# A change to a kernel

A Trainium2 kernel in Tile. Each change is traced through the code before it is run; then its result is given, and at the end why.

## The inputs

From the reference program:

~~~python
kernel_name = 'mk_prb_d1_jaxref_r8_60bc6a'
_drawn_inputs = setup_inputs
def setup_inputs(seed: int=0):
    np.random.seed(seed)
    _w = jnp.asarray
    def _L0_attn_setup():
        import jax, jax.numpy as jnp
        import numpy as np
        H = 16
        D = 128
        key = jax.random.key(seed)
        k1, k2, k3 = jax.random.split(key, 3)
        B, S, dim = (2, 256, 256)
        x = jax.random.normal(k1, (B, S, dim), dtype=jnp.float32)
        Wqkv = jax.random.normal(k2, ((H + 2 * H) * D, dim), dtype=jnp.float32) * 0.02
        Wout = jax.random.normal(k3, (dim, H * D), dtype=jnp.float32) * 0.02
        return {'x': x, 'Wqkv': Wqkv, 'Wout': Wout}
    _L0_attn_in = _L0_attn_setup()
    def _L0_ffn_setup():
        import jax, jax.numpy as jnp
        import numpy as np
        EPS = 1e-08
        def _quantize(w):
            gamma = jnp.mean(jnp.abs(w))
            return jnp.clip(jnp.round(w / (gamma + EPS)), -1.0, 1.0)
        def _bitlinear(x, w):
            return jnp.matmul(x, _quantize(w).T)
        key = jax.random.key(seed)
        k1, k2, k3, k4 = jax.random.split(key, 4)
        d, h = (256, 704)
        x = jax.random.normal(k1, (4, 256, d), dtype=jnp.float32)
        w1 = jax.random.normal(k2, (h, d), dtype=jnp.float32)
        w2 = jax.random.normal(k3, (h, d), dtype=jnp.float32)
        w3 = jax.random.normal(k4, (d, h), dtype=jnp.float32)
        return {'x': x, 'w1': w1, 'w2': w2, 'w3': w3}
    _L0_ffn_in = _L0_ffn_setup()
    _d = {'L0_attn_x': _L0_attn_in['x'], 'L0_attn_Wqkv': _L0_attn_in['Wqkv'], 'L0_attn_Wout': _L0_attn_in['Wout'], 'L0_ffn_w1': _L0_ffn_in['w1'], 'L0_ffn_w2': _L0_ffn_in['w2'], 'L0_ffn_w3': _L0_ffn_in['w3']}
    _x0 = _d['L0_attn_x']
    _d['L0_attn_x'] = jax.random.normal(jax.random.fold_in(jax.random.key(seed), 1), (1, 2048, 256), dtype=_x0.dtype)
    del _x0
    return _d
def setup_inputs(seed=0):
    import zlib
    import numpy as np
    out = dict(_drawn_inputs(seed))
    spreads = {}
    factors = {'L0_attn_Wqkv': 8.0, 'L0_attn_Wout': 8.0}
    for name, (base, spread) in spreads.items():
        noise = np.random.default_rng([zlib.crc32(name.encode()), seed]).standard_normal(out[name].shape)
        drawn = base * np.exp(spread * noise) if base else spread * noise
        out[name] = jnp.asarray(drawn.astype(out[name].dtype))
    for name, factor in factors.items():
        out[name] = (out[name] * factor).astype(out[name].dtype)
    return out
~~~

## The kernel

This version passes the check below.

~~~python
from contextlib import ExitStack
import concourse.bass as bass
import concourse.tile as tile
from concourse import mybir
from concourse.masks import make_identity
from concourse._compat import with_exitstack
F32 = mybir.dt.float32
AF = mybir.ActivationFunctionType
ALU = mybir.AluOpType
AX = mybir.AxisListType
LN_EPS = 1e-05
Q_EPS = 1e-08
@with_exitstack
def layernorm_attention_bitffn_kernel(
    ctx: ExitStack,
    tc: tile.TileContext,
    x: bass.AP,
    wqkvT: bass.AP,
    woutT: bass.AP,
    w1T: bass.AP,
    w2T: bass.AP,
    w3T: bass.AP,
    out: bass.AP,
):
    nc = tc.nc
    P = 128
    S, DM = x.shape
    FF = w1T.shape[1]
    D = P
    HD = woutT.shape[0]
    H = HD // D
    KC = DM // P
    QB = 512
    NB = S // QB
    TB = QB // P
    NKT = S // P
    KQ = NKT // TB
    HALF = S // 2
    FC = -(-FF // P)
    G = 2
    SCALE = D ** -0.5
    LEAD = TB + 2
    const = ctx.enter_context(tc.tile_pool(name="const", bufs=1))
    wpool = ctx.enter_context(tc.tile_pool(name="wpool", bufs=1))
    kvpool = ctx.enter_context(tc.tile_pool(name="kvpool", bufs=2))
    small = ctx.enter_context(tc.tile_pool(name="small", bufs=4))
    ps_s = ctx.enter_context(tc.tile_pool(name="ps_s", bufs=3, space=bass.MemoryType.PSUM))
    ps_av = ctx.enter_context(tc.tile_pool(name="ps_av", bufs=1, space=bass.MemoryType.PSUM))
    ps_m = ctx.enter_context(tc.tile_pool(name="ps_m", bufs=1, space=bass.MemoryType.PSUM))
    ident = const.tile([P, P], F32, tag="ident", name="ident")
    make_identity(nc, ident)
    ys = [const.tile([P, TB, DM], F32, tag=f"y{c}", name=f"y{c}") for c in range(NB)]
    xnT = const.tile([P, KC, S], F32, tag="xnT", name="xnT")
    for c in range(NB):
        nc.sync.dma_start(
            ys[c], x[c * QB : (c + 1) * QB, :].rearrange("(t p) d -> p t d", p=P)
        )
    weights = {}
    lead_in = True
    def load_weights(g: int, what: str):
        if what == "o":
            w = wpool.tile([P, G, DM], F32, tag="wo", name=f"wo{g}", bufs=2)
            src = woutT[g * G * D : (g + 1) * G * D, :].rearrange("(h p) e -> p h e", p=P)
        else:
            w = wpool.tile([P, KC, G * D], F32, tag=f"w{what}", name=f"w{what}{g}")
            lo = "qkv".index(what) * HD + g * G * D
            src = wqkvT[:, lo : lo + G * D].rearrange("(c p) e -> p c e", p=P)
        nc.sync.dma_start(w, src)
        weights[g, what] = w
    banks = []
    def bank(shape, name: str):
        pool, tag = ((ps_m, "m"), (ps_av, "av"))[len(banks) % 2] if lead_in else (ps_m, "m")
        banks.append(name)
        return pool.tile(shape, F32, tag=tag, name=name)
    kTs, qTs, vs = {}, {}, {}
    xnT_k = xnT.rearrange("p d (k j r) -> p d j k r", j=P // 32, r=32)
    def k_piece(h: int, c: int):
        if c == 0:
            kTs[h] = kvpool.tile([P, S], F32, tag="kT", name=f"kT{h}")
        w = weights[h // G, "k"]
        pm = bank([P, QB], f"pk{h}_{c}")
        for d in range(KC):
            nc.tensor.matmul(
                pm, w[:, d, bass.ts(h % G, D)], xnT_k[:, d, c],
                start=(d == 0), stop=(d == KC - 1),
            )
        nc.scalar.copy(kTs[h][:, bass.ts(c, QB)], pm)
    def q_piece(h: int, c: int):
        w = weights[h // G, "q"]
        pm = bank([P, QB], f"pq{h}_{c}")
        for d in range(KC):
            nc.tensor.matmul(
                pm, w[:, d, bass.ts(h % G, D)], xnT[:, d, bass.ts(c, QB)],
                start=(d == 0), stop=(d == KC - 1),
            )
        qT = kvpool.tile([P, QB], F32, tag="qT", name=f"qT{h}_{c}", bufs=NB + 1)
        nc.scalar.activation(qT, pm, AF.Copy, scale=SCALE)
        qTs[h, c] = qT
    NV = NKT // 2
    def v_piece(g: int, i: int):
        w = weights[g, "v"]
        pm = bank([P, 2, G * D], f"pv{g}_{i}")
        for j in range(2):
            for d in range(KC):
                nc.tensor.matmul(
                    pm[:, j, :], xnT[:, d, bass.ts(2 * i + j, P)], w[:, d, :],
                    start=(d == 0), stop=(d == KC - 1),
                )
        v = kvpool.tile([P, 2, G * D], F32, tag="v", name=f"v{g}_{i}", bufs=2 * NV)
        nc.scalar.copy(v, pm)
        vs[g, i] = v
    with tc.tile_pool(name="ffn", bufs=2) as fp, tc.tile_pool(name="ffw", bufs=1) as fw:
        w1s = fw.tile([P, KC, FF], F32, tag="w1", name="w1s")
        w2s = fw.tile([P, KC, FF], F32, tag="w2", name="w2s")
        w3s = fw.tile([P, FC, DM], F32, tag="w3", name="w3s")
        whole = FF // P
        rest = FF - whole * P
        for what in "vkqo":
            load_weights(0, what)
        nc.sync.dma_start(w1s, w1T.rearrange("(c p) f -> p c f", p=P))
        nc.sync.dma_start(w2s, w2T.rearrange("(c p) f -> p c f", p=P))
        if rest:
            nc.gpsimd.memset(w3s[:, whole, :], 0.0)
        nc.sync.dma_start(
            w3s[:, :whole, :], w3T[: whole * P, :].rearrange("(c p) e -> p c e", p=P)
        )
        if rest:
            nc.sync.dma_start(w3s[:rest, whole, :], w3T[whole * P :, :])
        for c in range(NB):
            y = ys[c]
            mv = small.tile([P, TB, 2], F32, tag="mv", name=f"mv{c}")
            for t in range(TB):
                st = small.tile([P, 6], F32, tag="st", name=f"st{c}_{t}")
                nc.vector.bn_stats(st, y[:, t, :])
                nc.vector.bn_aggr(mv[:, t, :], st)
            ve = small.tile([P, TB], F32, tag="ve", name=f"ve{c}")
            nc.vector.tensor_scalar(ve, mv[:, :, 1], LN_EPS, None, ALU.add)
            sd = small.tile([P, TB], F32, tag="sd", name=f"sd{c}")
            nc.scalar.activation(sd, ve, AF.Sqrt)
            r0 = small.tile([P, TB], F32, tag="r0", name=f"r0{c}")
            nc.vector.reciprocal(r0, sd)
            e0 = small.tile([P, TB], F32, tag="e0", name=f"e0{c}")
            nc.vector.tensor_tensor(e0, r0, r0, ALU.mult)
            nc.vector.tensor_tensor(e0, e0, ve, ALU.mult)
            nc.vector.tensor_scalar(e0, e0, -0.5, 1.5, ALU.mult, ALU.add)
            rstd = small.tile([P, TB], F32, tag="rstd", name=f"rstd{c}")
            nc.vector.tensor_tensor(rstd, r0, e0, ALU.mult)
            xn = fp.tile([P, TB, DM], F32, tag="xn", name=f"xn{c}")
            for t in range(TB):
                nc.vector.tensor_scalar(
                    xn[:, t, :], y[:, t, :], mv[:, t, 0:1], rstd[:, t : t + 1],
                    ALU.subtract, ALU.mult,
                )
            for d in range(KC):
                pt = ps_s.tile([P, 2, QB], F32, tag="s", name=f"pxn{c}_{d}")
                for t in range(TB):
                    nc.tensor.transpose(pt[:, 0, bass.ts(t, P)], xn[:, t, bass.ts(d, P)], ident)
                nc.scalar.copy(xnT[:, d, bass.ts(c, QB)], pt[:, 0])
        asum = fw.tile([P, 3], F32, tag="asum", name="asum")
        for i, w in enumerate((w1s, w2s, w3s)):
            nc.vector.tensor_reduce(
                asum[:, i : i + 1], w.rearrange("p c f -> p (c f)"), AX.X, ALU.add,
                apply_absolute_value=True,
            )
        ones = fw.tile([P, P], F32, tag="ones", name="ones")
        nc.gpsimd.memset(ones, 1.0)
        pg = ps_m.tile([P, QB], F32, tag="m", name="pg")
        nc.tensor.matmul(pg[:, :3], ones, asum, start=True, stop=True)
        pos = fw.tile([P, 3], F32, tag="pos", name="pos")
        neg = fw.tile([P, 3], F32, tag="neg", name="neg")
        nc.vector.tensor_scalar(
            pos, pg[:, :3], 0.5 / (FF * DM), 0.5 * Q_EPS, ALU.mult, ALU.add
        )
        nc.vector.tensor_scalar(neg, pos, -1.0, None, ALU.mult)
        for i, w in enumerate((w1s, w2s, w3s)):
            wf = w.rearrange("p c f -> p (c f)")
            low = fp.tile([P, FC * DM], F32, tag="low", name=f"low{i}", bufs=1)
            lo = low[:, : wf.shape[1]]
            nc.vector.tensor_scalar(lo, wf, neg[:, i : i + 1], None, ALU.is_lt)
            nc.vector.scalar_tensor_tensor(
                wf, wf, pos[:, i : i + 1], lo, ALU.is_gt, ALU.subtract
            )
        for c in range(NB):
            k_piece(0, c)
        q_piece(0, 0)
        for c in range(NB):
            hid = fp.tile([P, FC, QB], F32, tag="hid", name=f"hid{c}")
            for f in range(FC):
                m = min(P, FF - f * P)
                ph = ps_s.tile([P, 2, QB], F32, tag="s", name=f"ph{c}_{f}")
                for j, w in enumerate((w1s, w2s)):
                    for d in range(KC):
                        nc.tensor.matmul(
                            ph[:m, j, :], w[:, d, f * P : f * P + m], xnT[:, d, bass.ts(c, QB)],
                            start=(d == 0), stop=(d == KC - 1),
                        )
                sg = fp.tile([P, QB], F32, tag="sg", name=f"sg{c}_{f}")
                nc.scalar.activation(sg[:m], ph[:m, 0, :], AF.Sigmoid)
                nc.vector.tensor_tensor(hid[:m, f, :], sg[:m], ph[:m, 1, :], ALU.mult)
            for u in range(TB // 2):
                po = (ps_m, ps_av)[u % 2].tile(
                    [P, 2, DM], F32, tag=("m", "av")[u % 2], name=f"pf{c}_{u}"
                )
                for j in range(2):
                    t = 2 * u + j
                    for f in range(FC):
                        m = min(P, FF - f * P)
                        nc.tensor.matmul(
                            po[:, j, :], hid[:m, f, bass.ts(t, P)], w3s[:m, f, :],
                            start=(f == 0), stop=(f == FC - 1),
                        )
                nc.vector.tensor_tensor(
                    ys[c][:, 2 * u : 2 * u + 2, :], po, ys[c][:, 2 * u : 2 * u + 2, :], ALU.add
                )
    ppool = ctx.enter_context(tc.tile_pool(name="ppool", bufs=2))
    apool = ctx.enter_context(tc.tile_pool(name="apool", bufs=2))
    NQ = P // 32
    SP_DMAS = 10
    blocks = [(h, b) for h in range(H) for b in range(NB)]
    sums, rinvs, oTs, parts, pTs, avs = {}, {}, {}, {}, {}, {}
    def scores(v: int):
        n, t = divmod(v, TB)
        h, b = blocks[n]
        halves, ps = [], []
        mx = small.tile([P, 2], F32, tag="mx", name=f"mx{v}")
        for i in range(2):
            s = ps_s.tile([P, HALF], F32, tag="s", name=f"s{v}_{i}")
            for j in range(HALF // QB):
                nc.tensor.matmul(
                    s[:, bass.ts(j, QB)], qTs[h, b][:, bass.ts(t, P)],
                    kTs[h][:, i * HALF + j * QB : i * HALF + (j + 1) * QB],
                    start=True, stop=True,
                )
            nc.vector.tensor_reduce(mx[:, i : i + 1], s, AX.X, ALU.max)
            halves.append(s)
        nm = small.tile([P, 1], F32, tag="nm", name=f"nm{v}")
        nc.vector.tensor_reduce(nm, mx, AX.X, ALU.max, negate=True)
        if t == 0:
            sums[n] = small.tile([P, TB, 2], F32, tag="sum", name=f"sum{n}")
        part = ppool.tile([P, NQ, S // NQ], F32, tag="part", name=f"part{v}", bufs=3)
        for i, s in enumerate(halves):
            p = ppool.tile([P, HALF], F32, tag="p", name=f"p{v}_{i}", bufs=3)
            nc.scalar.activation(
                p, s, AF.Exp, bias=nm, accum_out=sums[n][:, t, i : i + 1],
            )
            ps.append(p)
        parts[v] = ps, part
    def exchanged(v: int):
        ps, part = parts[v]
        for j in range(NQ):
            for g in range(NQ):
                (nc.scalar if NQ * j + g >= SP_DMAS else nc.sync).dma_start(
                    part[bass.ts(j, 32), g, :],
                    ps[j // 2][bass.ts(g, 32), bass.ts(j % 2, S // NQ)],
                )
    def inverses(n: int):
        ri = small.tile([P, TB], F32, tag="ri", name=f"ri{n}")
        nc.vector.tensor_tensor(ri, sums[n][:, :, 0], sums[n][:, :, 1], ALU.add)
        nc.vector.reciprocal(ri, ri)
        rinvs[n] = ri
    def transposed(v: int):
        n, t = divmod(v, TB)
        if t == 0:
            pTs[n] = apool.tile([P, TB, NQ, S // NQ], F32, tag="pT", name=f"pT{n}")
        part = parts.pop(v)[1]
        for g in range(0, NQ, 2):
            nc.vector.transpose(pTs[n][:, t, g : g + 2], part[:, g : g + 2])
    def weighted(n: int, k: int):
        h, b = blocks[n]
        if k == 0:
            avs[n] = ps_av.tile([P, QB], F32, tag="av", name=f"av{n}")
        nc.tensor.matmul(
            avs[n], vs[h // G, k // 2][:, k % 2, bass.ts(h % G, D)],
            pTs[n].rearrange("p t g (k q) -> p (t g) k q", q=32)[:, :, k, :],
            start=(k == 0), stop=(k == NKT - 1),
        )
        if k == NKT - 1:
            oT = apool.tile([P, QB], F32, tag="oT", name=f"oT{n}", bufs=1)
            nc.scalar.copy(oT, avs.pop(n))
            oTs[n] = oT
    def projected(n: int, u: int):
        h, b = blocks[n]
        pm = ps_m.tile([P, 2, DM], F32, tag="m", name=f"po{n}_{u}")
        for j in range(2):
            nc.tensor.matmul(
                pm[:, j, :], oTs[n][:, bass.ts(2 * u + j, P)], weights[h // G, "o"][:, h % G, :],
                start=True, stop=True,
            )
        for j in range(2):
            t = 2 * u + j
            nc.vector.scalar_tensor_tensor(
                ys[b][:, t, :], pm[:, j, :], rinvs[n][:, t : t + 1], ys[b][:, t, :],
                ALU.mult, ALU.add,
            )
        if u == TB // 2 - 1 and h == H - 1:
            nc.sync.dma_start(
                out[b * QB : (b + 1) * QB, :].rearrange("(t p) d -> p t d", p=P), ys[b]
            )
    NBK = len(blocks)
    GB = G * NB
    before = {1: [("q", 1)], 2: [("v", 2)], 5: [("v", 7)]}
    after = {
        0: [("v", 0)], 1: [("v", 1)], 2: [("v", 3), ("v", 4)], 3: [("v", 5), ("v", 6)],
        4: [("q", 2)], 5: [("q", 3)],
    }
    def first_pieces(todo):
        for what, i in todo:
            (q_piece if what == "q" else v_piece)(0, i)
    warm = small.tile([P, 1], F32, tag="warm", name="warm")
    with tc.manual_schedule():
        nc.scalar.activation(warm, ident[:, 0:1], AF.Exp)
        for u in range(-LEAD, NBK * TB):
            n, t = divmod(u, TB)
            v = u + LEAD
            lead_in = u < 0
            if lead_in:
                first_pieces(before.get(v, ()))
            if v < NBK * TB:
                scores(v)
                h, b = blocks[v // TB]
            if lead_in:
                first_pieces(after[v])
                if v == LEAD - 1 and H > G:
                    load_weights(1, "v")
            elif t == 0:
                if n // GB + 1 < H // G:
                    v_piece(n // GB + 1, n % GB)
            elif t == 1:
                if n:
                    inverses(n - 1)
                    projected(n - 1, 0)
                if n % GB == GB - 1 and n // GB + 2 < H // G:
                    load_weights(n // GB + 2, "v")
            elif t == 2:
                if n % GB == 1 and n // GB + 1 < H // G:
                    load_weights(n // GB + 1, "o")
            if v < NBK * TB and h + 1 < H:
                if v % TB == 0:
                    k_piece(h + 1, b)
                elif v % TB == 1:
                    q_piece(h + 1, b)
                if h % G == 0 and b == NB - 1 and h // G + 1 < H // G:
                    if v % TB == 2:
                        load_weights(h // G + 1, "k")
                    elif v % TB == 3:
                        load_weights(h // G + 1, "q")
            if v < NBK * TB:
                exchanged(v)
            if u >= 0:
                for k in range(t * KQ, (t + 1) * KQ):
                    weighted(n, k)
            if v > 1 and v - 2 < NBK * TB:
                transposed(v - 2)
            if u >= 0 and t == 1 and n:
                projected(n - 1, 1)
        inverses(NBK - 1)
        for u in range(TB // 2):
            projected(NBK - 1, u)
def kernel(**inputs):
    import numpy as _np
    import concourse.bacc as _bacc
    import concourse.tile as _tile
    from concourse import mybir as _mybir
    from concourse.bass_utils import run_bass_kernel_spmd as _run
    x = _np.asarray(inputs["L0_attn_x"])
    laid = {
        "x": x.reshape(x.shape[1:]),
        "wqkvT": _np.asarray(inputs["L0_attn_Wqkv"]).T,
        "woutT": _np.asarray(inputs["L0_attn_Wout"]).T,
        "w1T": _np.asarray(inputs["L0_ffn_w1"]).T,
        "w2T": _np.asarray(inputs["L0_ffn_w2"]).T,
        "w3T": _np.asarray(inputs["L0_ffn_w3"]).T,
    }
    nc = _bacc.Bacc("TRN2", target_bir_lowering=False, num_devices=1)
    arrays, args = {}, []
    for name, a in laid.items():
        a = _np.ascontiguousarray(a)
        arrays[f"in_{name}_dram"] = a
        args.append(
            nc.dram_tensor(
                f"in_{name}_dram", a.shape, _mybir.dt.from_np(a.dtype), kind="ExternalInput"
            ).ap()
        )
    args.append(
        nc.dram_tensor(
            "out_0_dram", laid["x"].shape, _mybir.dt.from_np(x.dtype), kind="ExternalOutput"
        ).ap()
    )
    with _tile.TileContext(nc) as tc:
        layernorm_attention_bitffn_kernel(tc, *args)
    r = _run(nc, [arrays], core_ids=[0])
    return r.results[0]["out_0_dram"].reshape(x.shape)
~~~

## The check

Each version is built for the chip and then run in the instruction-level simulator with its race detector on. The run must end, and the outputs must be finite and agree with the reference within bounds. A version can fail by a data race, a semaphore race, a deadlock, NaN or inf, wrong values, a read of memory that it has not written, or a refusal by the build. The simulator fills memory that was never written with NaN and refuses most reads of bytes that still belong to an earlier tile. Tile gives a tile its slot at its first write; tiles of one tag take their slots in the order in which the code first writes them, while other ready work may be reordered; a deadlock over slots is found when the kernel is built. The race detector takes semaphore waits and drains, with what follows from them, as order. Queue order serves between TensorE's matmuls and transposes, except in the row-tile case below; on another engine it does not order a compute instruction's write after an earlier compute instruction's read, whatever the distance. It also counts as data races, when nothing orders them, two engines on one PSUM bank and 32-partition quadrant, reads included; two matmuls from different row tiles of one tiling mode into one bank and quadrant; and two Pool instructions in which different Q7 cores both read or both write the same 16 partitions, the cores being counted from each operand's start partition. A wait on an engine's compute instruction covers its earlier compute instructions. Most reads of SBUF or PSUM bytes last written under another tensor's name are refused, padding included.

## Change 1, to the kernel above

~~~diff
--- before.py
+++ after.py
@@ -5,6 +5,7 @@
 from concourse.masks import make_identity
 from concourse._compat import with_exitstack
 F32 = mybir.dt.float32
+F32R = mybir.dt.float32r
 AF = mybir.ActivationFunctionType
 ALU = mybir.AluOpType
 AX = mybir.AxisListType
@@ -51,10 +52,6 @@
     make_identity(nc, ident)
     ys = [const.tile([P, TB, DM], F32, tag=f"y{c}", name=f"y{c}") for c in range(NB)]
     xnT = const.tile([P, KC, S], F32, tag="xnT", name="xnT")
-    for c in range(NB):
-        nc.sync.dma_start(
-            ys[c], x[c * QB : (c + 1) * QB, :].rearrange("(t p) d -> p t d", p=P)
-        )
     weights = {}
     lead_in = True
     def load_weights(g: int, what: str):
@@ -109,113 +106,185 @@
         v = kvpool.tile([P, 2, G * D], F32, tag="v", name=f"v{g}_{i}", bufs=2 * NV)
         nc.scalar.copy(v, pm)
         vs[g, i] = v
-    with tc.tile_pool(name="ffn", bufs=2) as fp, tc.tile_pool(name="ffw", bufs=1) as fw:
-        w1s = fw.tile([P, KC, FF], F32, tag="w1", name="w1s")
-        w2s = fw.tile([P, KC, FF], F32, tag="w2", name="w2s")
-        w3s = fw.tile([P, FC, DM], F32, tag="w3", name="w3s")
+    ppool = ctx.enter_context(tc.tile_pool(name="ppool", bufs=2))
+    front = ExitStack()
+    fw = front.enter_context(tc.tile_pool(name="ffw", bufs=1))
+    def loads(fraw):
+        def load_x(c: int, lo: int, hi: int, queue):
+            queue.dma_start(
+                ys[c][:, lo:hi],
+                x[c * QB + lo * P : c * QB + hi * P, :].rearrange("(t p) d -> p t d", p=P),
+            )
+        load_x(0, 0, 1, nc.sync)
+        load_x(0, 1, 2, nc.scalar)
+        load_x(0, 2, TB, nc.sync)
+        load_x(1, 0, TB, nc.scalar)
+        for what in "qv":
+            load_weights(0, what)
+        load_x(2, 0, TB, nc.sync)
+        load_x(3, 0, TB, nc.sync)
+        raw = []
+        for i, (src, cols) in enumerate(((w1T, FF), (w2T, FF))):
+            w = fraw.tile([P, KC, FF], F32, tag=f"w{i}", name=f"w{i}s")
+            nc.sync.dma_start(w, src.rearrange("(c p) f -> p c f", p=P))
+            raw.append(w)
+        w = fraw.tile([P, FC, DM], F32, tag="w2", name="w2s")
         whole = FF // P
         rest = FF - whole * P
-        for what in "vkqo":
-            load_weights(0, what)
-        nc.sync.dma_start(w1s, w1T.rearrange("(c p) f -> p c f", p=P))
-        nc.sync.dma_start(w2s, w2T.rearrange("(c p) f -> p c f", p=P))
         if rest:
-            nc.gpsimd.memset(w3s[:, whole, :], 0.0)
+            nc.gpsimd.memset(w[:, whole, :], 0.0)
         nc.sync.dma_start(
-            w3s[:, :whole, :], w3T[: whole * P, :].rearrange("(c p) e -> p c e", p=P)
+            w[:, :whole, :], w3T[: whole * P, :].rearrange("(c p) e -> p c e", p=P)
         )
         if rest:
-            nc.sync.dma_start(w3s[:rest, whole, :], w3T[whole * P :, :])
-        for c in range(NB):
-            y = ys[c]
-            mv = small.tile([P, TB, 2], F32, tag="mv", name=f"mv{c}")
+            nc.sync.dma_start(w[:rest, whole, :], w3T[whole * P :, :])
+        raw.append(w)
+        for what in "ko":
+            load_weights(0, what)
+        return raw
+    def normalized(fraw, c: int):
+        y = ys[c]
+        mv = small.tile([P, TB, 2], F32, tag="mv", name=f"mv{c}")
+        for t in range(TB):
+            st = small.tile([P, 6], F32, tag="st", name=f"st{c}_{t}")
+            nc.vector.bn_stats(st, y[:, t, :])
+            nc.vector.bn_aggr(mv[:, t, :], st)
+        ve = small.tile([P, TB], F32, tag="ve", name=f"ve{c}")
+        nc.vector.tensor_scalar(ve, mv[:, :, 1], LN_EPS, None, ALU.add)
+        sd = small.tile([P, TB], F32, tag="sd", name=f"sd{c}")
+        nc.scalar.activation(sd, ve, AF.Sqrt)
+        r0 = small.tile([P, TB], F32, tag="r0", name=f"r0{c}")
+        nc.vector.reciprocal(r0, sd)
+        e0 = small.tile([P, TB], F32, tag="e0", name=f"e0{c}")
+        nc.vector.tensor_tensor(e0, r0, r0, ALU.mult)
+        nc.vector.tensor_tensor(e0, e0, ve, ALU.mult)
+        nc.vector.tensor_scalar(e0, e0, -0.5, 1.5, ALU.mult, ALU.add)
+        rstd = small.tile([P, TB], F32, tag="rstd", name=f"rstd{c}")
+        nc.vector.tensor_tensor(rstd, r0, e0, ALU.mult)
+        xn = fraw.tile([P, TB, DM], F32, tag="xn", name=f"xn{c}", bufs=2)
+        for t in range(TB):
+            nc.vector.tensor_scalar(
+                xn[:, t, :], y[:, t, :], mv[:, t, 0:1], rstd[:, t : t + 1],
+                ALU.subtract, ALU.mult,
+            )
+        return xn
+    def turned(xn, c: int):
+        pt = ps_s.tile([P, KC, QB], F32, tag="s", name=f"pxn{c}")
+        for d in range(KC):
             for t in range(TB):
-                st = small.tile([P, 6], F32, tag="st", name=f"st{c}_{t}")
-                nc.vector.bn_stats(st, y[:, t, :])
-                nc.vector.bn_aggr(mv[:, t, :], st)
-            ve = small.tile([P, TB], F32, tag="ve", name=f"ve{c}")
-            nc.vector.tensor_scalar(ve, mv[:, :, 1], LN_EPS, None, ALU.add)
-            sd = small.tile([P, TB], F32, tag="sd", name=f"sd{c}")
-            nc.scalar.activation(sd, ve, AF.Sqrt)
-            r0 = small.tile([P, TB], F32, tag="r0", name=f"r0{c}")
-            nc.vector.reciprocal(r0, sd)
-            e0 = small.tile([P, TB], F32, tag="e0", name=f"e0{c}")
-            nc.vector.tensor_tensor(e0, r0, r0, ALU.mult)
-            nc.vector.tensor_tensor(e0, e0, ve, ALU.mult)
-            nc.vector.tensor_scalar(e0, e0, -0.5, 1.5, ALU.mult, ALU.add)
-            rstd = small.tile([P, TB], F32, tag="rstd", name=f"rstd{c}")
-            nc.vector.tensor_tensor(rstd, r0, e0, ALU.mult)
-            xn = fp.tile([P, TB, DM], F32, tag="xn", name=f"xn{c}")
-            for t in range(TB):
-                nc.vector.tensor_scalar(
-                    xn[:, t, :], y[:, t, :], mv[:, t, 0:1], rstd[:, t : t + 1],
-                    ALU.subtract, ALU.mult,
-                )
-            for d in range(KC):
-                pt = ps_s.tile([P, 2, QB], F32, tag="s", name=f"pxn{c}_{d}")
-                for t in range(TB):
-                    nc.tensor.transpose(pt[:, 0, bass.ts(t, P)], xn[:, t, bass.ts(d, P)], ident)
-                nc.scalar.copy(xnT[:, d, bass.ts(c, QB)], pt[:, 0])
-        asum = fw.tile([P, 3], F32, tag="asum", name="asum")
-        for i, w in enumerate((w1s, w2s, w3s)):
-            nc.vector.tensor_reduce(
-                asum[:, i : i + 1], w.rearrange("p c f -> p (c f)"), AX.X, ALU.add,
-                apply_absolute_value=True,
-            )
-        ones = fw.tile([P, P], F32, tag="ones", name="ones")
-        nc.gpsimd.memset(ones, 1.0)
-        pg = ps_m.tile([P, QB], F32, tag="m", name="pg")
-        nc.tensor.matmul(pg[:, :3], ones, asum, start=True, stop=True)
-        pos = fw.tile([P, 3], F32, tag="pos", name="pos")
-        neg = fw.tile([P, 3], F32, tag="neg", name="neg")
+                nc.tensor.transpose(pt[:, d, bass.ts(t, P)], xn[:, t, bass.ts(d, P)], ident)
+        nc.scalar.copy(xnT[:, :, bass.ts(c, QB)], pt)
+    ones = fw.tile([P, P], F32, tag="ones", name="ones")
+    quantized = {}
+    def magnitude(fraw, i: int, w):
+        wf = w.rearrange("p c f -> p (c f)")
+        low = fraw.tile([P, FC * DM], mybir.dt.bfloat16, tag="abs", name=f"abs{i}")
+        asum = fraw.tile([P, 1], F32, tag=f"asum{i}", name=f"asum{i}")
+        nc.scalar.activation(low[:, : wf.shape[1]], wf, AF.Abs, accum_out=asum)
+        pg = bank([P, QB], f"pg{i}")
+        nc.tensor.matmul(pg[:, :1], ones, asum, start=True, stop=True)
+        pos = fraw.tile([P, 1], F32, tag=f"pos{i}", name=f"pos{i}")
+        neg = fraw.tile([P, 1], F32, tag=f"neg{i}", name=f"neg{i}")
+        return wf, pg, pos, neg
+    def quantize(fraw, i: int, w, wf, pg, pos, neg):
         nc.vector.tensor_scalar(
-            pos, pg[:, :3], 0.5 / (FF * DM), 0.5 * Q_EPS, ALU.mult, ALU.add
+            pos, pg[:, :1], 0.5 / (FF * DM), 0.5 * Q_EPS, ALU.mult, ALU.add
         )
         nc.vector.tensor_scalar(neg, pos, -1.0, None, ALU.mult)
-        for i, w in enumerate((w1s, w2s, w3s)):
-            wf = w.rearrange("p c f -> p (c f)")
-            low = fp.tile([P, FC * DM], F32, tag="low", name=f"low{i}", bufs=1)
-            lo = low[:, : wf.shape[1]]
-            nc.vector.tensor_scalar(lo, wf, neg[:, i : i + 1], None, ALU.is_lt)
-            nc.vector.scalar_tensor_tensor(
-                wf, wf, pos[:, i : i + 1], lo, ALU.is_gt, ALU.subtract
-            )
+        low = fraw.tile([P, FC * DM], F32, tag="low", name=f"low{i}")
+        lo = low[:, : wf.shape[1]]
+        wq = fw.tile(list(w.shape), F32R, tag=f"w{i}q", name=f"w{i}q")
+        nc.vector.tensor_scalar(lo, wf, neg, None, ALU.is_lt)
+        nc.vector.scalar_tensor_tensor(
+            wq.rearrange("p c f -> p (c f)"), wf, pos, lo, ALU.is_gt, ALU.subtract
+        )
+        quantized[i] = wq
+    xs, hids, yTs = {}, {}, {}
+    def halved(high, low, full):
+        nc.scalar.copy(high, full)
+        nc.vector.tensor_tensor(low, full, high, ALU.subtract)
+    def halved_x(c: int):
+        xs[c] = [
+            fw.tile([P, KC, QB], F32R, tag=f"x{i}", name=f"x{i}{c}", bufs=2) for i in "hl"
+        ]
+        halved(xs[c][0], xs[c][1], xnT[:, :, bass.ts(c, QB)])
+    def hidden(fp, c: int, f: int):
+        m = min(P, FF - f * P)
+        ph = ps_s.tile([P, 2, QB], F32, tag="s", name=f"ph{c}_{f}")
+        todo = [(d, i) for i in (1, 0) for d in range(KC)]
+        for j in range(2):
+            for d, i in todo:
+                nc.tensor.matmul(
+                    ph[:m, j, :], quantized[j][:, d, f * P : f * P + m], xs[c][i][:, d],
+                    start=((d, i) == todo[0]), stop=((d, i) == todo[-1]),
+                )
+        sg = fp.tile([P, QB], F32, tag="sg", name=f"sg{c}_{f}", bufs=2)
+        nc.scalar.activation(sg[:m], ph[:m, 0, :], AF.Sigmoid)
+        nc.vector.tensor_tensor(sg[:m], sg[:m], ph[:m, 1, :], ALU.mult)
+        hid = [fp.tile([P, QB], F32R, tag=f"hid{i}", name=f"hid{i}{c}_{f}", bufs=4) for i in "hl"]
+        halved(hid[0][:m], hid[1][:m], sg[:m])
+        hids[c, f] = hid
+    def summed(fp, c: int, f: int):
+        m = min(P, FF - f * P)
+        if f == 0:
+            yTs[c] = [
+                (ps_m, ps_av)[e].tile([P, QB], F32, tag=("m", "av")[e], name=f"pf{c}_{e}")
+                for e in range(DM // P)
+            ]
+        hid = hids.pop((c, f))
+        for e in range(DM // P):
+            for i in (1, 0):
+                nc.tensor.matmul(
+                    yTs[c][e], quantized[2][:m, f, bass.ts(e, P)], hid[i][:m],
+                    start=(f == 0 and i == 1), stop=(f == FC - 1 and i == 0),
+                )
+        if f == FC - 1:
+            yT = fp.tile([P, DM // P, QB], F32, tag="yT", name=f"yT{c}", bufs=1)
+            for e in range(DM // P):
+                nc.scalar.copy(yT[:, e], yTs[c][e])
+            yTs[c] = yT
+    def added(c: int):
+        yT = yTs.pop(c)
+        pt = ps_s.tile([P, 2, QB], F32, tag="s", name=f"pyt{c}")
+        ptv = pt.rearrange("p a (b e) -> p (a b) e", e=DM)
+        for t in range(TB):
+            for e in range(DM // P):
+                nc.tensor.transpose(
+                    ptv[:, t, bass.ts(e, P)], yT[:, e, bass.ts(t, P)], ident
+                )
+        nc.vector.tensor_tensor(ys[c], ptv, ys[c], ALU.add)
+    with tc.manual_schedule():
+        nc.gpsimd.memset(ones, 1.0)
+        with tc.tile_pool(name="fraw", bufs=1) as fraw:
+            raw = loads(fraw)
+            xns = {c: normalized(fraw, c) for c in range(2)}
+            sums_of = {}
+            for c in range(NB):
+                turned(xns.pop(c), c)
+                q_piece(0, c)
+                v_piece(0, 2 * c)
+                if c < len(raw):
+                    sums_of[c] = magnitude(fraw, c, raw[c])
+                if c + 2 < NB:
+                    xns[c + 2] = normalized(fraw, c + 2)
+            for i, w in enumerate(raw):
+                quantize(fraw, i, w, *sums_of[i])
+                if i == 0:
+                    halved_x(0)
         for c in range(NB):
             k_piece(0, c)
-        q_piece(0, 0)
-        for c in range(NB):
-            hid = fp.tile([P, FC, QB], F32, tag="hid", name=f"hid{c}")
-            for f in range(FC):
-                m = min(P, FF - f * P)
-                ph = ps_s.tile([P, 2, QB], F32, tag="s", name=f"ph{c}_{f}")
-                for j, w in enumerate((w1s, w2s)):
-                    for d in range(KC):
-                        nc.tensor.matmul(
-                            ph[:m, j, :], w[:, d, f * P : f * P + m], xnT[:, d, bass.ts(c, QB)],
-                            start=(d == 0), stop=(d == KC - 1),
-                        )
-                sg = fp.tile([P, QB], F32, tag="sg", name=f"sg{c}_{f}")
-                nc.scalar.activation(sg[:m], ph[:m, 0, :], AF.Sigmoid)
-                nc.vector.tensor_tensor(hid[:m, f, :], sg[:m], ph[:m, 1, :], ALU.mult)
-            for u in range(TB // 2):
-                po = (ps_m, ps_av)[u % 2].tile(
-                    [P, 2, DM], F32, tag=("m", "av")[u % 2], name=f"pf{c}_{u}"
-                )
-                for j in range(2):
-                    t = 2 * u + j
-                    for f in range(FC):
-                        m = min(P, FF - f * P)
-                        nc.tensor.matmul(
-                            po[:, j, :], hid[:m, f, bass.ts(t, P)], w3s[:m, f, :],
-                            start=(f == 0), stop=(f == FC - 1),
-                        )
-                nc.vector.tensor_tensor(
-                    ys[c][:, 2 * u : 2 * u + 2, :], po, ys[c][:, 2 * u : 2 * u + 2, :], ALU.add
-                )
-    ppool = ctx.enter_context(tc.tile_pool(name="ppool", bufs=2))
-    apool = ctx.enter_context(tc.tile_pool(name="apool", bufs=2))
+        fp = front.enter_context(tc.tile_pool(name="ffn", bufs=2))
+        chunks = [(c, f) for c in range(NB) for f in range(FC)]
+        for i, (c, f) in enumerate(chunks):
+            hidden(fp, c, f)
+            if f == 2 and c + 1 < NB:
+                halved_x(c + 1)
+            if i > 1:
+                summed(fp, *chunks[i - 2])
+            if f == 3 and c:
+                added(c - 1)
     NQ = P // 32
-    SP_DMAS = 10
+    SP_DMAS = 11
     blocks = [(h, b) for h in range(H) for b in range(NB)]
     sums, rinvs, oTs, parts, pTs, avs = {}, {}, {}, {}, {}, {}
     def scores(v: int):
@@ -298,29 +367,30 @@
             )
     NBK = len(blocks)
     GB = G * NB
-    before = {1: [("q", 1)], 2: [("v", 2)], 5: [("v", 7)]}
-    after = {
-        0: [("v", 0)], 1: [("v", 1)], 2: [("v", 3), ("v", 4)], 3: [("v", 5), ("v", 6)],
-        4: [("q", 2)], 5: [("q", 3)],
+    first = {
+        1: [("v", 0, 1), ("v", 0, 3)], 2: [("v", 0, 5), ("v", 0, 7)],
+        3: [("k", 1, 0), ("k", 1, 1)], 4: [("k", 1, 2), ("q", 1, 0)], 5: [("k", 1, 3), ("q", 1, 1)],
     }
-    def first_pieces(todo):
-        for what, i in todo:
-            (q_piece if what == "q" else v_piece)(0, i)
-    warm = small.tile([P, 1], F32, tag="warm", name="warm")
+    made = {p for todo in first.values() for p in todo}
     with tc.manual_schedule():
-        nc.scalar.activation(warm, ident[:, 0:1], AF.Exp)
         for u in range(-LEAD, NBK * TB):
             n, t = divmod(u, TB)
             v = u + LEAD
             lead_in = u < 0
-            if lead_in:
-                first_pieces(before.get(v, ()))
             if v < NBK * TB:
                 scores(v)
                 h, b = blocks[v // TB]
             if lead_in:
-                first_pieces(after[v])
-                if v == LEAD - 1 and H > G:
+                for what, hg, i in first.get(v, ()):
+                    {"q": q_piece, "k": k_piece, "v": v_piece}[what](hg, i)
+                if v == 0:
+                    for c, f in chunks[-2:]:
+                        summed(fp, c, f)
+                elif v == 1:
+                    added(NB - 1)
+                    front.close()
+                    apool = ctx.enter_context(tc.tile_pool(name="apool", bufs=2))
+                elif v == 3 and H > G:
                     load_weights(1, "v")
             elif t == 0:
                 if n // GB + 1 < H // G:
@@ -335,9 +405,9 @@
                 if n % GB == 1 and n // GB + 1 < H // G:
                     load_weights(n // GB + 1, "o")
             if v < NBK * TB and h + 1 < H:
-                if v % TB == 0:
+                if v % TB == 0 and ("k", h + 1, b) not in made:
                     k_piece(h + 1, b)
-                elif v % TB == 1:
+                elif v % TB == 1 and ("q", h + 1, b) not in made:
                     q_piece(h + 1, b)
                 if h % G == 0 and b == NB - 1 and h // G + 1 < H // G:
                     if v % TB == 2:
~~~

### Trace

1. Hunks, in order.
 - `F32R` is added as a dtype name.
 - The early loads of `ys` are removed and reappear in `loads`, on the sync and scalar queues.
 - The front part becomes functions: `loads`, `normalized`, `turned`, `magnitude`, `quantize`, `halved_x`, `hidden`, `summed`, `added`. Pools are `fw` and later `fp` in `front`, and `fraw` inside a `with`; `ppool` opens earlier.
 - `magnitude` takes a PSUM tile from `bank` (tags "m" and "av", one slot each); `quantize` reads it.
 - FFN matmuls use F32R tiles `w{i}q`, `xh`, `xl`, `hidh`, `hidl`; FFN sums sit in tags "m" and "av" and return through a tag "s" tile.
 - The whole front part is under `tc.manual_schedule()`.
 - `SP_DMAS` goes from 10 to 11.
 - Lead-in: `first` replaces `before`/`after`, `made` skips pieces already made, the last two `summed` calls and one `added` move into the lead-in, and `front.close()` and `apool` sit at v == 1. `warm` is removed.

2. Loads. Does every `ys` byte get written before `bn_stats`? Chunk 0 gets t ranges 0:1, 1:2 and 2:4; chunks 1 to 3 get 0:TB. All four are covered and Tile orders the reads. With FF = 704, `whole` = 5 and `rest` = 64: the memset fills all of `w[:, 5, :]`, then the DMA overwrites rows 0 to 63. The padding is zero under the tile's own name. It adds nothing to the absolute sum, and quantizes to 0 because pos is above 0 and neg below 0.

3. SBUF while `fraw` is open, bytes per partition.
 - const: 512 + 16384 + 16384 = 33280.
 - wpool: 6144 + 4096 = 10240.
 - kvpool: 16384 + 10240 + 32768 = 59392.
 - ppool: 24576 + 12288 = 36864.
 - fw: 512 + 11264 + 6144 + 16384 = 34304.
 - fraw: 11264 + 6144 + 8192 + 3072 + 6144 + nine scalars at 32 = 35104.
 - small: eleven tags, four slots of 32 bytes = 1408.
 - Sum: 210592. The Trainium skill, on the SBUF page, gives about 208 KiB usable. It fits by about 2,200 bytes. Later `fp` takes 4096 + 16384 + 4096 = 24576, less than `fraw`.

4. PSUM space: "s" tiles hold 1024 floats, two banks, times 3 = 6 banks; "m" and "av" take one each. Total 8. `pt` of `turned` is [P, 2, 512], the same two banks, each matmul or transpose within one bank.

5. The slots of "m" and "av" in the first loop. `bank` picks by `len(banks) % 2` while `lead_in` is True. Each of trips 0 to 2 takes three tiles, an odd number:
 - c=0: pq0_0 index 0 "m"; pv0_0 index 1 "av"; pg0 index 2 "m".
 - c=1: pq0_1 index 3 "av"; pv0_2 index 4 "m"; pg1 index 5 "av".
 - c=2: pq0_2 index 6 "m"; pv0_4 index 7 "av"; pg2 index 8 "m".
 - c=3: pq0_3 index 9 "av"; pv0_6 index 10 "m".

 The q and v pieces are drained at once by `nc.scalar.activation` or `nc.scalar.copy`. When is pg0 drained? `magnitude` only writes it: `nc.tensor.matmul(pg[:, :1], ones, asum, start=True, stop=True)`. Its sole reader is `nc.vector.tensor_scalar(pos, pg[:, :1], ...)`, in `quantize`, and `quantize` is called in the second loop, after all four trips.

6. Can pv0_2 get the one "m" slot? Its first matmul needs pg0's release, which needs the `pos` instruction of `quantize(0)`. Who stands before that on VectorE? In code order, `normalized(2)` at the end of trip 0 and `normalized(3)` at the end of trip 1. `normalized(3)` needs `sd3`, made by `nc.scalar.activation(sd, ve, AF.Sqrt)`. On ScalarE the code order in trip 1 is: copy of pxn1, the q activation, `nc.scalar.copy(v, pm)` of pv0_2, Abs of weight 1, then the Sqrt for sd3. The copy of pv0_2 waits for TensorE's pv0_2 matmuls.

 The chain is: pv0_2 matmul waits for VectorE `pos0`; `pos0` stands behind `normalized(3)`; that waits for ScalarE's sd3; sd3 stands behind the copy of pv0_2; the copy waits for the pv0_2 matmul. It closes on itself.

7. Would reordering open it? `pos0` depends only on pg0's matmul, and its tile has its own tag `pos0`, so a free scheduler could move it ahead of `normalized(3)`. The block is, however, under `with tc.manual_schedule():`, whose name and whose use for the hand-pipelined attention loop indicate that code order is kept on each engine. Its implementation is not printed. Under kept order nothing releases the slot. The same pattern recurs: pv0_4 needs pg1's "av" slot, and pq0_2 stands behind pv0_2.

 In the passing version `pg` was read right after its matmul and in a freely scheduled part, so no such hold existed.

8. Remaining front tags. "xn" has two slots: xn2 waits for the transposes of `turned(0)`, already issued; xn3 for those of `turned(1)`, also issued before pv0_2. "abs" is written by ScalarE alone, and Tile adds the waits. "low" has one slot, read by the following VectorE instruction. None holds up anything.

9. F32R operands. `hidden` pairs `quantized[j]` with `xs[c][i]`, both F32R; `summed` pairs `quantized[2][:m, ...]` with `hid[i][:m]`, both F32R and m = 64 at f = 5. The quantized weights are -1, 0 and 1. High plus low parts retain most of the value's precision, so no large error is visible. The start and stop flags name the first and last matmul of each accumulation; one group occupies each bank of `ph`, and pf tiles have separate banks, so the zero-region rule of the PSUM page of the Trainium skill is kept.

10. FFN tail. `summed` lags by two chunks; "hid" has 4 slots for at most three live chunks. pf tiles of c+1 start after the copies of `yTs[c]`. `added(c - 1)` runs at f == 3, after `summed(c-1, 5)` at f == 1. At v == 0 the last two sums run, at v == 1 `added(3)`, then the pools close in stack order and `apool` opens before the first `transposed` at v == 2.

11. Lead-in pieces. v pieces 0, 2, 4 and 6 come from the front and 1, 3, 5 and 7 from `first`. q0 pieces are all made in the front. k1 and q1 pieces are in `made`, so they are not repeated; the remaining q1_2 and q1_3 follow in the normal loop. kT0 and kT1 are the two slots. Nothing missing.

12. Weighing. Values, space and initialization hold up. The fault met first is the single-slot hold on pg0: pv0_2 needs a slot whose only releasing read stands later, behind work that depends on pv0_2. With order kept, this is certain and would be found when the kernel is built. The one reservation is the unseen freedom left by `manual_schedule`. The forecast is a deadlock.

Verdict before the run: it deadlocks (chance of passing: 17 in 100).

### Result

The version deadlocked.

~~~text
DeadlockException: Deadlock detected!
Tile pv0_2_255 (needed by I-256, InstMatmult from kernel.py::102) is waiting for a slot of tag 'm' of pool 'ps_m' (bufs=1); all of that tag's slots are held by pg0_206.
If the tiles on a line above must be live at the same time, raise bufs= for their tag or give some of them another tag.
  line 459, in kernel: with _tile.TileContext(nc) as tc:
~~~

## Trying a fix

Steps 5 and 6 found this: pg0_206 holds the only 'm' slot when pv0_2_255 (I-256) asks for it, since quantize alone reads pg. The read must stand in magnitude, which also frees pg1 and pg2 before their tags are wanted again.

~~~diff
--- before.py
+++ after.py
@@ -186,10 +186,10 @@
         pos = fraw.tile([P, 1], F32, tag=f"pos{i}", name=f"pos{i}")
         neg = fraw.tile([P, 1], F32, tag=f"neg{i}", name=f"neg{i}")
-        return wf, pg, pos, neg
-    def quantize(fraw, i: int, w, wf, pg, pos, neg):
         nc.vector.tensor_scalar(
             pos, pg[:, :1], 0.5 / (FF * DM), 0.5 * Q_EPS, ALU.mult, ALU.add
         )
         nc.vector.tensor_scalar(neg, pos, -1.0, None, ALU.mult)
+        return wf, pos, neg
+    def quantize(fraw, i: int, w, wf, pos, neg):
         low = fraw.tile([P, FC * DM], F32, tag="low", name=f"low{i}")
         lo = low[:, : wf.shape[1]]
~~~

In each of trips 0 to 2, pos and neg now precede the next normalized call on VectorE. They wait only for the Abs sum and the pg matmul, neither of which needs later VectorE work, so the slot returns. No tile, byte or bank is added. A second fault could still lie in the F32R matmuls, the roughly 2,200 bytes of slack or the pool handover at v == 1; the recount finds none, so passing is likely. Chance of passing: 77 in 100.

The patched version passed the check.

The pass confirms that the earlier read cures the fault for the check; the patched version was not run on a chip. No run tested the pg1 and pg2 holds alone. One forecast phrase is false, "In each of trips 0 to 2": `if c + 2 < NB:` leaves trip 2 without a `normalized` call. Given up: `normalized(2)` and `normalized(3)` now stand behind weight sums. The try's "must" is too strong: a read placed in the loop right after `magnitude` gives the same order, and one tag "s" tile for all three sums would keep the sums out of "m" and "av".

## Why change 1 failed

The deciding rule, stated by the check, is that a tile takes its slot at its first write, and that tiles of one tag are first written in code order. With one slot, the earlier tile's last reader must be able to run before the next tile's first write. Before the change, all three sums shared one `pg`, and no later "m" tile was first written ahead of its read.

On a chip. The build stops while the instructions are being ordered, so no program exists and nothing reaches a chip.

The trace in hindsight. The forecast of a deadlock was right. Steps 5 and 6 decided it and hold; the bank indices 0 to 10 and the 210592 bytes of step 3 recount the same. Step 7 rested on a reading of `manual_schedule`, whose code is not printed; the deadlock agrees with that reading. Step 7's further hold, pv0_4 against pg1 on "av", follows by the same count, but the run stopped before it. Its circle would close through `halved_x(0)`, not `normalized(3)`: `pos1` stands behind a VectorE subtraction that needs a ScalarE copy, and that copy stands behind the copy of pv0_4. The patched version lacks it too, because each `pos` read now stands in `magnitude`, in the trip that writes its sum.

To carry over. When a tile's last use moves later in code whose order is kept, list the later tiles of its tag that are first written before that use, running any alternating tag choice by hand. Where they need more than `bufs` slots, the code deadlocks if that use, or work ahead of it on its engine, depends on the tile that waits for the slot.
